# A change to a kernel

A Trainium2 kernel in raw Bass. Each change is traced through the code before it is run; then its result is given, and at the end why.

## The inputs

From the reference program:

~~~python
kernel_name = 'mk_sandwich_d1_jaxref_r8_37ff7d'
~~~

The reference program's inputs, by name, type and shape:

~~~text
L0_attn_x: float32 [2, 1024, 128]
L0_attn_in_proj_w: float32 [512, 128]
L0_attn_conv_w: float32 [256, 4]
L0_attn_conv_b: float32 [256]
L0_attn_x_proj_w: float32 [96, 256]
L0_attn_dt_proj_w: float32 [256, 64]
L0_attn_dt_proj_b: float32 [256]
L0_attn_A_log: float32 [256, 16]
L0_attn_D: float32 [256]
L0_attn_out_proj_w: float32 [128, 256]
L0_attn_c_fc_w: float32 [256, 128]
L0_attn_c_proj_w: float32 [128, 256]
L0_ffn_Ws: float32 [128, 8]
L0_ffn_bs: float32 [8]
L0_ffn_W1: float32 [8, 128, 512]
L0_ffn_b1: float32 [8, 512]
L0_ffn_W2: float32 [8, 512, 128]
L0_ffn_b2: float32 [8, 128]
~~~

## The kernel

This version passes the check below. Parts that the changes do not touch are left out, as marked.

~~~python
from contextlib import ExitStack
import concourse.bass as bass
from concourse import mybir
ALU = mybir.AluOpType
ACT = mybir.ActivationFunctionType
F32 = mybir.dt.float32
BF16 = mybir.dt.bfloat16
I32 = mybir.dt.int32
AX_X = mybir.AxisListType.X
LN_EPS = 1e-05
RMS_EPS = 2.0 ** -23
ONE_BITS = 30
def sandwich_kernel(nc, x, in_w_t, conv_w, conv_b, xp_w_t, dt_w_t, dt_b, a_log, d_skip, out_w_t,
                    fc_w_t, pr_w_t, ws, bs, w1, b1, w2, b2, out):
    B, T, DM = x.shape
    DI = conv_w.shape[0]
    NS = a_log.shape[1]
    TAPS = conv_w.shape[1]
    R = dt_w_t.shape[0]
    E, _, F = w1.shape
    P = 128
    N = B * T
    NT = N // P
    TB = T // P
    CH = 512
    HC = T // CH
    CT = CH // P
    H = DI // P
    XR = R + 2 * NS
    LO = 16
    KSEL = N // E
    SH = KSEL // P
    HI = KSEL // LO
    LOW_HI = P // LO
    FK = F // P
    FH = fc_w_t.shape[1] // P
    RING = 4
    STEP_BITS = 3
    NTHR = 2 ** STEP_BITS - 1
    ROUNDS = ONE_BITS // STEP_BITS
    CLEARED = 48
    NC = B * HC
    NLOADS = 14
    assert E * HI == P and DM == P and H == 2 and HC == 2 and TB == 8 and E * NT == P and SH == 2 and FH == 2 and 2 * NC == 8
    assert NS % RING == 0 and ROUNDS * STEP_BITS == ONE_BITS
    bc_dram = nc.dram_tensor("bc_rows", (B, 2, NS, T), F32, kind="Internal").ap()
    ROW = DM + E
    xb_dram = nc.dram_tensor("ffn_in_rows", (N, ROW), F32, kind="Internal").ap()
    fin_dram = nc.dram_tensor("ffn_sum_rows", (N, DM), F32, kind="Internal").ap()
    with ExitStack() as ctx:
        def sb(name, shape, dt=F32):
            return ctx.enter_context(nc.sbuf_tensor(name, shape, dt))
        def sem(name):
            return ctx.enter_context(nc.semaphore(name))
        win = sb("win", [P, 2 * DI])
        convw = sb("convw", [P, H, TAPS])
        xpw = sb("xpw", [P, H, XR])
# ... lines 58 to 63 left out
        b2r = sb("b2r", [P, E, DM])
# ... lines 65 to 70 left out
        ident = sb("ident", [P, P])
# ... lines 72 to 74 left out
        earlier = sb("earlier_token", [P, P], BF16)
# ... lines 76 to 88 left out
        X = sb("X", [P, NT, DM])
        XA = sb("XA", [P, NT, DM])
        LG = sb("LG", [P, E, NT])
        XC = sb("XC", [P, B, H, T])
        SZ = sb("SZ", [P, B, H, T])
        DT = sb("DT", [P, B, H, T])
        DU = sb("DU", [P, B, H, T])
        DA = sb("DA", [P, 2, H, T])
        DB = sb("DB", [P, RING, H, T])
        BC = sb("BC", [P, RING, 2, T])
        bst = sb("bst", [P, NC, CT, 6])
        mv = sb("mv", [P, NC, CT, 2])
        vv = sb("vv", [P, NC, 2, CT])
        rs = sb("rs", [P, NC, 2, CT])
        DAf = DA[:, :, :, :].rearrange("p r h t -> p (r h t)")
        DBf = DB[:, :, :, :].rearrange("p r h t -> p (r h t)")
        BCf = BC[:, :, :, :].rearrange("p r w t -> p (r w t)")
        def lent(ring, at, *dims):
            n = 1
            for d in dims:
                n *= d
            names = " ".join(f"d{i}" for i in range(len(dims)))
            kw = {f"d{i}": d for i, d in enumerate(dims)}
            v = ring[:, at:at + n]
            return v.rearrange(f"p ({names}) -> p {names}", **kw) if len(dims) > 1 else v
        NX = H * (TAPS - 1 + T)
# ... lines 115 to 118 left out
        tmp1 = [lent(DBf, (2 * b) * H * T, HC, H, CH) for b in range(B)]
        tmp2 = [lent(DBf, (2 * b + 1) * H * T, HC, H, CH) for b in range(B)]
# ... lines 121 to 133 left out
        PT = sb("PT", [P, NT, E])
# ... lines 135 to 147 left out
        BCb = BCf.bitcast(BF16)
        ohh = lent(BCb, 0, NT, E, HI)
        ohl = lent(BCb, NT * E * HI, NT, E, LO)
        ohv = lent(BCb, NT * E * (HI + LO), NT, 2, E, LO)
        reach = lent(DAf.bitcast(BF16), 0, NT, NTHR, E)
        dm = sb("dm", [P, 2, E, LO])
        dv = sb("dv", [P, 2, LO])
        tok = sb("tok", [P, LO])
        spread = sb("spread", [P, LOW_HI, LO])
        idx = sb("idx", [P, E + 2, SH], I32)
        gidx = [sb(f"gidx{i}", [P, SH], I32) for i in range(2)]
        sidx = [sb(f"sidx{i}", [P, SH], I32) for i in range(2)]
        prob = [sb(f"prob{i}", [P, SH]) for i in range(2)]
        w1s = lent(DAf, 1024, 2, F)
        w2s = lent(DAf, 2048, 2, FK, DM)
        xi = [lent(DBf, i * 288, SH, ROW) for i in range(2)]
        xiT = [lent(DBf, 7168 + i * 256, KSEL) for i in range(2)]
        hT = [lent(DBf, 1024 + i * 1024, FK, KSEL) for i in range(2)]
        ost = [lent(DBf, 3072 + i * 256, SH, DM) for i in range(2)]
        NC5 = NT // CT
        bst5 = sb("bst5", [P, NC5, CT, 6])
        mv5 = sb("mv5", [P, NC5, CT, 2])
# ... lines 170 to 174 left out
        PS = ctx.enter_context(nc.psum_tensor("PS", [P, 8, CH], F32))
# ... lines 176 to 182 left out
        s_dtp = sem("dt_product"); s_ex = sem("softplus_parts"); s_e1 = sem("softplus_head"); s_sp = sem("softplus_tail")
# ... lines 184 to 191 left out
        s_xbp = sem("ffn_in_turned"); s_xbt = sem("ffn_in_t"); s_lp = sem("logit_product"); s_lg = sem("logits")
        s_sub = sem("logits_less_max"); s_pe = sem("exp_logits"); s_pr = sem("probs")
        s_cn = sem("counts"); s_ct = sem("counts_summed"); s_rw = sem("row_sums"); s_rt = sem("rows_summed")
        s_gt = [sem(f"gathered{i}") for i in range(2)]
        s_wl = [sem(f"expert_weights{i}") for i in range(2)]
        s_xtu = sem("gathered_turned"); s_xit = sem("gathered_t"); s_hp = sem("w1_product"); s_ge = sem("gelu")
        s_o2 = sem("w2_product"); s_os = sem("expert_out"); s_sc = sem("scattered")
        s_fl = [sem(f"ffn_sum_loaded{i}") for i in range(NC5)]
        s_st5 = sem("ln4_stats"); s_r5 = sem("ln4_scales"); s_res = sem("result"); s_out = sem("stored"); s_pt = sem("probs_by_token"); s_pw = sem("probs_stored"); s_nm = sem("ln4_normed"); s_oh = sem("one_hots"); s_dp = sem("slot_tokens"); s_spd = sem("slot_tokens_spread"); s_ixp = sem("index_product"); s_nb = sem("ln4_shifts")
        s_past = sem("past_a_wait"); s_th = sem("thresholds"); s_gi = sem("gather_indices"); s_si = sem("scatter_indices"); s_v5 = sem("ln4_variances"); s_ab = sem("softplus_abs"); s_eu = sem("softplus_exp")
        convb = vcol[:, NB1:NB1 + 2]
        dtb = vcol[:, NB1 + 2:NB1 + 4]
        dcol = vcol[:, NB1 + 4:NB1 + 6]
# ... lines 205 to 208 left out
        def _(sp):
            for c in range(NC):
                ts = slice(c * CT, (c + 1) * CT)
                sp.dma_start(X[:, ts, :], x_rows[:, ts, :]).then_inc(s_x[c], 16)
                if c == 0:
                    sp.dma_start(win[:, :], in_w_t).then_inc(s_wi, 16)
            loads = [
                (vrows[0:NB1, :], b1.rearrange("e (k p) -> (e k) p", p=P)),
# ... lines 217 to 236 left out
            for b in range(B):
                with sp.Fori(0, NS // RING) as it:
                    s = it * RING
                    for i in range(RING):
                        sp.wait_ge(s_dB, s + (b * NS + i + 1))
                        sp.wait_ge(s_g, s + (b * NS + i + 1))
                        sp.dma_start(BC[:, i, :, :],
                                     bc_dram[b, :, s + i, :].unsqueeze(0).broadcast_to([P, 2, T])
                                     ).then_inc(s_bc[i], 16)
            for c in range(NC):
                sp.wait_ge(s_xb, c + 1)
                sp.dma_start(xb_dram.rearrange("(t p) d -> p t d", p=P)[:, c * CT:(c + 1) * CT, 0:DM],
                             xb[:, c, :, :]).then_inc(s_xw, 16)
            sp.wait_ge(s_pt, 1)
            sp.dma_start(xb_dram.rearrange("(t p) d -> p t d", p=P)[:, :, DM:ROW], PT[:, :, :]).then_inc(s_pw, 16)
            with sp.Fori(0, E // 2) as it:
                e = it * 2
                for u in range(2):
                    sp.wait_ge(s_o2, e + u + 1)
                    sp.dma_start(w1s[:, u, :], w1[e + u, :, :]).then_inc(s_wl[u], 16)
                    sp.dma_start(w2s[:, u, :, :], w2[e + u, :, :].rearrange("(k p) d -> p k d", p=P)
                                 ).then_inc(s_wl[u], 16)
            sp.wait_ge(s_sc, CLEARED + 32 * E)
            for c in range(NC5):
                sp.dma_start(fin[:, c, :, :], fin_dram.rearrange("(t p) d -> p t d", p=P)[:, c * CT:(c + 1) * CT, :]
                             ).then_inc(s_fl[c], 16)
            for c in range(NC5):
                sp.wait_ge(s_res, c + 1)
                sp.dma_start(out_rows[:, c * CT:(c + 1) * CT, :], res[:, c, :, :]).then_inc(s_out, 16)
            sp.wait_ge(s_out, 16 * NC5)
        @block.gpsimd
        def _(pool):
# ... lines 269 to 294 left out
            for t in range(0, NT, 6):
                n = min(6, NT - t)
                pool.dma_start(fin_dram.rearrange("(t p) d -> p t d", p=P)[:, t:t + n, :],
                               zero[:, :].unsqueeze(1).broadcast_to([P, n, DM])).then_inc(s_sc, 16)
            for c in range(NC):
                b, hc = divmod(c, HC)
                n = slice(hc * CH, (hc + 1) * CH)
                pool.wait_ge(s_e1, c + 1)
                pool.tensor_tensor(tmp1[b][:, hc, :, :], DU[:, b, :, n], tmp1[b][:, hc, :, :], ALU.subtract)
                pool.drain()
                pool.wait_ge(s_ex, c + 1)
                pool.tensor_tensor(tmp1[b][:, hc, :, :], tmp1[b][:, hc, :, :], tmp2[b][:, hc, :, :], ALU.add).then_inc(s_sp, 1)
            pool.wait_ge(s_du, HC)
            for b in range(B):
                with pool.Fori(0, NS // RING) as it:
# ... lines 310 to 328 left out
                    pool.tensor_tensor(rs2[:, c, :], vv2[:, c, :], expn[:, 0:CT], ALU.pow).then_inc(scales, 1)
            pool.wait_ge(s_pr, 1)
            pool.tensor_copy(PT[:, :, :], LG[:, :, :].rearrange("p e t -> p t e")).then_inc(s_pt, 1)
            def gather(u, n):
                pool.wait_ge(s_gi, n)
                pool.sem_inc(s_past, 1)
                for j in range(SH):
                    pool.indirect_dma_start(
                        out=xi[u][:, j, :], out_offset=None, in_=xb_dram[:, :],
                        in_offset=bass.IndirectOffsetOnAxis(ap=gidx[u][:, j:j + 1], axis=0)).then_inc(s_gt[u], 16)
            def scatter(e, u):
                pool.wait_ge(s_os, e + (u + 3))
                pool.wait_ge(s_sc, e * 32 + (u * 32 + CLEARED))
                pool.sem_inc(s_past, 1)
                for j in range(SH):
                    pool.indirect_dma_start(
                        out=fin_dram[:, :], out_offset=bass.IndirectOffsetOnAxis(ap=sidx[u][:, j:j + 1], axis=0),
                        in_=ost[u][:, j, :], in_offset=None, compute_op=ALU.add).then_inc(s_sc, 16)
            pool.wait_ge(s_xw, 16 * NC)
            pool.wait_ge(s_sc, CLEARED)
            pool.wait_ge(s_pw, 16)
            for u in range(2):
                gather(u, u + 1)
            with pool.Fori(0, E // 2 - 1) as it:
                e = it * 2
                for u in range(2):
                    gather(u, e + (u + 3))
                for u in range(2):
                    scatter(e, u)
            for u in range(2):
                scatter(E - 2, u)
            for c in range(NT // CT):
                pool.wait_ge(s_st5, c + 1)
                pool.tensor_scalar(vv5[:, c, :], mv5[:, c, :, 1], LN_EPS, None, ALU.add).then_inc(s_v5, 1)
                pool.wait_ge(s_v5, c + 1)
                pool.tensor_tensor(rs5[:, c, :], vv5[:, c, :], expn[:, 0:CT], ALU.pow).then_inc(s_r5, 1)
        @block.scalar
        def _(act):
            act.sem_inc(s_xit, 2)
            act.sem_inc(s_ge, 2)
            for c in range(NC):
                act.wait_ge(s_xtp, c + 1)
                act.copy(xnT[:, c, :], PS[:, 2 * c, :]).then_inc(s_xt, 1)
            for c in range(NC):
                b, hc = divmod(c, HC)
# ... lines 374 to 377 left out
            for c in range(NC):
                b, hc = divmod(c, HC)
                n = slice(hc * CH, (hc + 1) * CH)
                act.wait_ge(s_zp, c + 1)
                act.activation(SZ[:, b, :, n], PS[:, 2 * c:2 * c + 2, :], ACT.Silu).then_inc(s_z, 1)
            for c in range(NC):
                b, hc = divmod(c, HC)
# ... lines 385 to 389 left out
            for c in range(NC):
                act.wait_ge(s_dbp, c + 1)
                act.copy(dbl[0:XR, c, :], PS[0:XR, 2 * c, :]).then_inc(s_db, 1)
            for c in range(NC):
                b, hc = divmod(c, HC)
                n = slice(hc * CH, (hc + 1) * CH)
                act.wait_ge(s_dtp, c + 1)
                for h in range(H):
                    act.activation(tmp2[b][:, hc, h, :], PS[:, 2 * c + h, :], ACT.Abs, bias=dtb[:, h:h + 1])
                    last = act.activation(DT[:, b, h, n], PS[:, 2 * c + h, :], ACT.Relu, bias=dtb[:, h:h + 1])
                last.then_inc(s_ab, 1)
            act.activation(aexp[:, :, :], alog[:, :, :], ACT.Exp).then_inc(s_ae, 1)
            for c in range(NC):
                b, hc = divmod(c, HC)
                n = slice(hc * CH, (hc + 1) * CH)
                act.wait_ge(s_ab, c + 1)
                act.activation(DU[:, b, :, n], tmp2[b][:, hc, :, :], ACT.Exp, scale=-1.0).then_inc(s_eu, 1)
            for c in range(NC):
                b, hc = divmod(c, HC)
                n = slice(hc * CH, (hc + 1) * CH)
                act.wait_ge(s_eu, c + 1)
                act.activation(tmp2[b][:, hc, :, :], DU[:, b, :, n], ACT.Ln, bias=1.0).then_inc(s_ex, 1)
            act.wait_ge(s_an, 1)
            act.wait_ge(s_bw, 16 * NC)
            act.wait_ge(s_du, HC)
            for b in range(B):
                with act.Fori(0, NS // RING) as it:
# ... lines 417 to 429 left out
            for c in range(NC):
                act.wait_ge(s_htp, c + 1)
                act.copy(hnT[:, c, :], PS[:, 2 * c + 1, :]).then_inc(s_ht, 1)
            for c in range(NC):
                act.wait_ge(s_fp, c + 1)
                act.activation(rel[:, c, :, :], PS[:, 2 * c:2 * c + 2, :], ACT.Relu).then_inc(s_re, 1)
            for c in range(NC):
                act.wait_ge(s_xbp, c + 1)
                act.copy(xbT[:, c, :], PS[:, 2 * c + 1, :]).then_inc(s_xbt, 1)
            act.wait_ge(s_sub, 1)
            act.activation(LG[:, :, :], LG[:, :, :], ACT.Exp).then_inc(s_pe, 1)
            with act.Fori(0, E // 2) as it:
                e = it * 2
                for u in range(2):
                    act.wait_ge(s_xtu, e + (u + 1))
                    act.copy(xiT[u][:, :], PS[:, 2 + u, 0:KSEL]).then_inc(s_xit, 1)
                for u in range(2):
                    act.wait_ge(s_hp, e + (u + 1))
                    act.wait_ge(s_o2, e + (u + 1))
                    for k in range(FK):
                        last = act.activation(hT[u][:, k, :], PS[:, 4 + 2 * u + k // 2, (k % 2) * KSEL:(k % 2 + 1) * KSEL],
                                              ACT.Gelu_apprx_tanh, bias=vcol[:, bass.ds(e * FK + (u * FK + k), 1)])
                    last.then_inc(s_ge, 1)
            for c in range(NC5):
                act.wait_ge(s_nb, c + 1)
                act.wait_ge(s_r5, c + 1)
                for j in range(CT):
# ... lines 457 to 460 left out
        def _(dve):
# ... lines 462 to 477 left out
            def layer_stats(rows, c, done):
                for j in range(CT):
                    dve.bn_stats(bst[:, c, j, :], rows(j))
                dve.drain()
                for j in range(CT):
                    last = dve.bn_aggr(mv[:, c, j, :], bst[:, c, j, :])
                last.then_inc(done, 1)
# ... lines 485 to 490 left out
                    last = dve.tensor_scalar(xn[:, c, j, :], X[:, c * CT + j, :], mv[:, c, j, 0:1],
                                             rs[:, c, 1, j:j + 1], ALU.subtract, ALU.mult)
                last.then_inc(s_xn, 1)
            for t in range(NT):
                c, j = divmod(t, CT)
                dve.tensor_scalar(XA[:, t, :], X[:, t, :], mv[:, c, j, 0:1], rs[:, c, 0, j:j + 1], ALU.subtract, ALU.mult)
            dve.wait_ge(s_vt, 1)
            dve.tensor_copy(vcol[:, :], PS[:, 7, 0:NB1 + 6]).then_inc(s_vc, 1)
            dve.wait_ge(s_vc, 1)
# ... lines 500 to 514 left out
                    if k < TAPS - 1:
                        dve.drain()
                last.then_inc(s_cv, 1)
            dve.wait_ge(s_ae, 1)
            dve.tensor_scalar(aneg[:, :, :], aexp[:, :, :], -1.0, None, ALU.mult).then_inc(s_an, 1)
            for c in range(NC):
                b, hc = divmod(c, HC)
                n = slice(hc * CH, (hc + 1) * CH)
                dve.wait_ge(s_eu, c + 1)
                dve.tensor_scalar(tmp1[b][:, hc, :, :], DU[:, b, :, n], 1.0, -1.0, ALU.add, ALU.add).then_inc(s_e1, 1)
            for c in range(NC):
                b, hc = divmod(c, HC)
                n = slice(hc * CH, (hc + 1) * CH)
                dve.wait_ge(s_sp, c + 1)
                dve.tensor_tensor(tmp1[b][:, hc, :, :], tmp1[b][:, hc, :, :], DU[:, b, :, n], ALU.min)
                dve.drain()
                dve.tensor_tensor(DT[:, b, :, n], DT[:, b, :, n], tmp1[b][:, hc, :, :], ALU.add)
                dve.drain()
                dve.tensor_tensor(DU[:, b, :, n], DT[:, b, :, n], XC[:, b, :, n], ALU.mult).then_inc(s_du, 1)
            for b in range(B):
                with dve.Fori(0, NS // RING) as it:
# ... lines 536 to 629 left out
            def ranks(tile_totals, among_tile):
                dve.tensor_copy(tot[:, :, :], tile_totals)
                dve.drain()
                dve.tensor_tensor_scan(flat(run[:, :, :]), flat(fresh[:, :, :]), flat(tot[:, :, :]), 0.0, ALU.mult, ALU.add)
                dve.drain()
                dve.tensor_tensor(rank[:, :, :], run[:, :, :], tot[:, :, :], ALU.subtract)
                dve.drain()
                dve.tensor_tensor(rank[:, :, :], rank[:, :, :], among_tile, ALU.add)
                dve.drain()
# ... lines 639 to 669 left out
            dve.tensor_tensor(ohv[:, :, 1, :, :].rearrange("p t e l -> p t (e l)"),
                              ohl[:, :, :, :].rearrange("p t e l -> p t (e l)"),
                              iota_b[:, 0:NT].unsqueeze(2).broadcast_to([P, NT, E * LO]), ALU.mult).then_inc(s_oh, 1)
            dve.wait_ge(s_dp, 1)
            dve.tensor_tensor(dm[:, :, :, :].rearrange("p v e l -> p v e l"),
# ... lines 675 to 681 left out
            dve.tensor_tensor(spread[:, :, :], tok[:, :].unsqueeze(1).broadcast_to([P, LOW_HI, LO]),
                              of_slot8[:, :].unsqueeze(2).broadcast_to([P, LOW_HI, LO]), ALU.mult).then_inc(s_spd, 1)
            dve.wait_ge(s_ixp, 1)
            dve.memset(idx[:, E:E + 2, :], 0)
            dve.tensor_copy(idx[:, 0:E, :].rearrange("p e j -> p (e j)"), PS[:, 3, 0:E * SH])
            dve.drain()
            for u in range(2):
                dve.tensor_copy(gidx[u][:, :], idx[:, u, :]).then_inc(s_gi, 1)
            with dve.Fori(0, E // 2) as it:
                e = it * 2
                for u in range(2):
                    dve.wait_ge(s_xtu, e + (u + 1))
                    dve.tensor_copy(prob[u][:, :], xi[u][:, :, bass.ds(e + (DM + u), 1)].rearrange("p j o -> p (j o)"))
                    dve.drain()
                    dve.tensor_copy(gidx[u][:, :], idx[:, e + (u + 2), :]).then_inc(s_gi, 1)
                for u in range(2):
                    dve.wait_ge(s_o2, e + (u + 3))
                    dve.wait_ge(s_sc, e * 32 + (u * 32 + CLEARED - 32))
                    for j in range(SH):
                        dve.tensor_tensor(ost[u][:, j, :], PS[:, u, j * DM:(j + 1) * DM], b2r[:, e + u, :], ALU.add)
                    dve.tensor_copy(sidx[u][:, :], idx[:, e + u, :])
                    dve.drain()
                    for j in range(SH):
                        last = dve.tensor_scalar(ost[u][:, j, :], ost[u][:, j, :], prob[u][:, j:j + 1],
                                                 None, ALU.mult)
                    last.then_inc(s_os, 1)
            for c in range(NC5):
                dve.wait_ge(s_fl[c], 16)
# ... lines 710 to 715 left out
            for c in range(NC5):
                dve.wait_ge(s_r5, c + 1)
                dve.scalar_tensor_tensor(nb5[:, c, :], mv5[:, c, :, 0], -1.0, rs5[:, c, :], ALU.mult, ALU.mult).then_inc(s_nb, 1)
            for c in range(NC5):
                dve.wait_ge(s_nm, c + 1)
                dve.tensor_tensor(res[:, c, :, :], fin[:, c, :, :], XA[:, c * CT:(c + 1) * CT, :], ALU.add).then_inc(s_res, 1)
        @block.tensor
        def _(pe):
# ... lines 724 to 745 left out
                    last = pe.matmul(PS[:, 2 * c + h, :], win[:, DI + h * P:DI + (h + 1) * P], xnT[:, c, :],
                                     start=True, stop=True)
                last.then_inc(s_zp, 1)
            for c in range(NC):
                b, hc = divmod(c, HC)
                n = slice(hc * CH, (hc + 1) * CH)
                pe.wait_ge(s_xc, c + 1)
                for h in range(H):
                    last = pe.matmul(PS[0:XR, 2 * c, :], xpw[:, h, :], XC[:, b, h, n], start=(h == 0), stop=(h == H - 1))
                last.then_inc(s_dbp, 1)
            for c in range(NC):
                pe.wait_ge(s_db, c + 1)
                for h in range(H):
                    last = pe.matmul(PS[:, 2 * c + h, :], dtw[:, h * P:(h + 1) * P], dbl[0:R, c, :],
                                     start=True, stop=True)
                last.then_inc(s_dtp, 1)
            pe.wait_ge(s_dd, 1)
            for c in range(NC):
                b, hc = divmod(c, HC)
                pe.wait_ge(s_ab, c + 1)
                for h in range(H):
                    pe.matmul(PS[:, 2 * c + h, :], diagd[:, h, :], XC[:, b, h, hc * CH:(hc + 1) * CH],
                              start=True, stop=False, skip_group_check=True)
            for b in range(B):
# ... lines 770 to 826 left out
            for k in range(2):
                pe.matmul(PS[:, 6, k * P:(k + 1) * P], ones_b[:, :], flat(ge[:, k, :, :]), start=True, stop=True)
            pe.matmul(PS[:, 6, 2 * P:3 * P], earlier[:, :], flat(ge[:, 1, :, :]), start=True, stop=True).then_inc(s_rt, 1)
            pe.wait_ge(s_rw, 2)
            pe.matmul(PS[:, 5, 0:P], ones_b[:, :], flat(sel[:, :, :]), start=True, stop=True)
            pe.matmul(PS[:, 5, P:2 * P], earlier[:, :], flat(sel[:, :, :]), start=True, stop=True).then_inc(s_rt, 1)
            pe.wait_ge(s_oh, 1)
            for t in range(NT):
# ... lines 835 to 837 left out
            pe.wait_ge(s_spd, 1)
            pe.matmul(PS[:, 3, 0:E * SH], spread[:, :, :].rearrange("p a l -> p (a l)"),
                      of_half[:, :, :].rearrange("p e j -> p (e j)"), start=True, stop=True).then_inc(s_ixp, 1)
            with pe.Fori(0, E // 2) as it:
                e = it * 2
                for u in range(2):
                    pe.wait_ge(s_gt[u], e * 16 + 32)
                    pe.wait_ge(s_xit, e + (u + 1))
                    for j in range(SH):
                        last = pe.transpose(PS[:, 2 + u, j * P:(j + 1) * P], xi[u][:, j, 0:DM], ident[:, :])
                    last.then_inc(s_xtu, 1)
                for u in range(2):
                    pe.wait_ge(s_xit, e + (u + 3))
                    pe.wait_ge(s_wl[u], e * 16 + 32)
                    pe.wait_ge(s_ge, e + (u + 1))
                    for k in range(FK):
                        last = pe.matmul(PS[:, 4 + 2 * u + k // 2, (k % 2) * KSEL:(k % 2 + 1) * KSEL],
                                         w1s[:, u, k * P:(k + 1) * P], xiT[u][:, :], start=True, stop=True)
                    last.then_inc(s_hp, 1)
                for u in range(2):
                    pe.wait_ge(s_ge, e + (u + 3))
                    pe.wait_ge(s_os, e + (u + 1))
                    for j in range(SH):
                        o = PS[:, u, j * DM:(j + 1) * DM]
                        for k in range(FK):
                            last = pe.matmul(o, hT[u][:, k, j * P:(j + 1) * P], w2s[:, u, k, :],
                                             start=(k == 0), stop=(k == FK - 1))
                    last.then_inc(s_o2, 1)
_INS = ["x", "in_proj_w", "conv_w", "conv_b", "x_proj_w", "dt_proj_w", "dt_proj_b", "A_log", "D", "out_proj_w",
        "c_fc_w", "c_proj_w"]
_TURNED = {"in_proj_w", "x_proj_w", "dt_proj_w", "out_proj_w", "c_fc_w", "c_proj_w"}
_FFN = ["Ws", "bs", "W1", "b1", "W2", "b2"]
def kernel(**inputs):
# ... lines 871 to 876 left out
    for name in ["L0_attn_" + n for n in _INS] + ["L0_ffn_" + n for n in _FFN]:
# ... lines 878 to 882 left out
        args.append(nc.dram_tensor(f"in_{name}_dram", a.shape, _mybir.dt.from_np(a.dtype), kind="ExternalInput").ap())
    out = nc.dram_tensor("out_0_dram", inputs["L0_attn_x"].shape, _mybir.dt.float32, kind="ExternalOutput").ap()
# ... lines 885 to 888 left out
~~~

## The check

Each version is built for the chip and then run in the instruction-level simulator with its race detector on. The run must end, and the outputs must be finite and agree with the reference within bounds. A version can fail by a data race, a semaphore race, a deadlock, NaN or inf, wrong values, a read of memory that it has not written, or a refusal by the build. The simulator fills memory that was never written with NaN and refuses most reads of bytes that still belong to an earlier tile.

## Change 1, to the kernel above

~~~diff
--- before.py
+++ after.py
@@ -35,11 +35,13 @@
     FK = F // P
     FH = fc_w_t.shape[1] // P
     RING = 4
+    XP = 4
     STEP_BITS = 3
     NTHR = 2 ** STEP_BITS - 1
     ROUNDS = ONE_BITS // STEP_BITS
     CLEARED = 48
     NC = B * HC
+    TAILS = 3
     NLOADS = 14
     assert E * HI == P and DM == P and H == 2 and HC == 2 and TB == 8 and E * NT == P and SH == 2 and FH == 2 and 2 * NC == 8
     assert NS % RING == 0 and ROUNDS * STEP_BITS == ONE_BITS
@@ -149,21 +151,18 @@
         ohh = lent(BCb, 0, NT, E, HI)
         ohl = lent(BCb, NT * E * HI, NT, E, LO)
         ohv = lent(BCb, NT * E * (HI + LO), NT, 2, E, LO)
-        reach = lent(DAf.bitcast(BF16), 0, NT, NTHR, E)
+        reach = lent(BCb, 2 * 6144, NT, NTHR, E)
         dm = sb("dm", [P, 2, E, LO])
         dv = sb("dv", [P, 2, LO])
         tok = sb("tok", [P, LO])
         spread = sb("spread", [P, LOW_HI, LO])
-        idx = sb("idx", [P, E + 2, SH], I32)
-        gidx = [sb(f"gidx{i}", [P, SH], I32) for i in range(2)]
-        sidx = [sb(f"sidx{i}", [P, SH], I32) for i in range(2)]
-        prob = [sb(f"prob{i}", [P, SH]) for i in range(2)]
-        w1s = lent(DAf, 1024, 2, F)
-        w2s = lent(DAf, 2048, 2, FK, DM)
-        xi = [lent(DBf, i * 288, SH, ROW) for i in range(2)]
-        xiT = [lent(DBf, 7168 + i * 256, KSEL) for i in range(2)]
-        hT = [lent(DBf, 1024 + i * 1024, FK, KSEL) for i in range(2)]
-        ost = [lent(DBf, 3072 + i * 256, SH, DM) for i in range(2)]
+        idx = sb("idx", [P, E, SH], I32)
+        w1s = lent(DAf, 0, XP, F)
+        w2s = lent(DAf, XP * F, XP, FK, DM)
+        xi = [lent(DBf, i * SH * ROW, SH, ROW) for i in range(XP)]
+        hT = [lent(DBf, 2048 + i * 1024, FK, KSEL) for i in range(2)]
+        ost = [lent(DBf, 4096 + i * 256, SH, DM) for i in range(2)]
+        xiT = [lent(DBf, 4608 + i * 256, KSEL) for i in range(2)]
         NC5 = NT // CT
         bst5 = sb("bst5", [P, NC5, CT, 6])
         mv5 = sb("mv5", [P, NC5, CT, 2])
@@ -192,13 +191,13 @@
         s_xbp = sem("ffn_in_turned"); s_xbt = sem("ffn_in_t"); s_lp = sem("logit_product"); s_lg = sem("logits")
         s_sub = sem("logits_less_max"); s_pe = sem("exp_logits"); s_pr = sem("probs")
         s_cn = sem("counts"); s_ct = sem("counts_summed"); s_rw = sem("row_sums"); s_rt = sem("rows_summed")
-        s_gt = [sem(f"gathered{i}") for i in range(2)]
-        s_wl = [sem(f"expert_weights{i}") for i in range(2)]
+        s_gt = [sem(f"gathered{i}") for i in range(XP)]
+        s_wl = [sem(f"expert_weights{i}") for i in range(XP)]
         s_xtu = sem("gathered_turned"); s_xit = sem("gathered_t"); s_hp = sem("w1_product"); s_ge = sem("gelu")
         s_o2 = sem("w2_product"); s_os = sem("expert_out"); s_sc = sem("scattered")
         s_fl = [sem(f"ffn_sum_loaded{i}") for i in range(NC5)]
         s_st5 = sem("ln4_stats"); s_r5 = sem("ln4_scales"); s_res = sem("result"); s_out = sem("stored"); s_pt = sem("probs_by_token"); s_pw = sem("probs_stored"); s_nm = sem("ln4_normed"); s_oh = sem("one_hots"); s_dp = sem("slot_tokens"); s_spd = sem("slot_tokens_spread"); s_ixp = sem("index_product"); s_nb = sem("ln4_shifts")
-        s_past = sem("past_a_wait"); s_th = sem("thresholds"); s_gi = sem("gather_indices"); s_si = sem("scatter_indices"); s_v5 = sem("ln4_variances"); s_ab = sem("softplus_abs"); s_eu = sem("softplus_exp")
+        s_th = sem("thresholds"); s_idx = sem("indices"); s_v5 = sem("ln4_variances"); s_ab = sem("softplus_abs"); s_vm = sem("softplus_max"); s_eu = sem("softplus_exp")
         convb = vcol[:, NB1:NB1 + 2]
         dtb = vcol[:, NB1 + 2:NB1 + 4]
         dcol = vcol[:, NB1 + 4:NB1 + 6]
@@ -247,15 +246,17 @@
                 sp.wait_ge(s_xb, c + 1)
                 sp.dma_start(xb_dram.rearrange("(t p) d -> p t d", p=P)[:, c * CT:(c + 1) * CT, 0:DM],
                              xb[:, c, :, :]).then_inc(s_xw, 16)
+            def load_expert(e):
+                sp.dma_start(w1s[:, e % XP, :], w1[e, :, :]).then_inc(s_wl[e % XP], 16)
+                sp.dma_start(w2s[:, e % XP, :, :], w2[e, :, :].rearrange("(k p) d -> p k d", p=P)
+                             ).then_inc(s_wl[e % XP], 16)
+            for e in range(XP):
+                load_expert(e)
             sp.wait_ge(s_pt, 1)
             sp.dma_start(xb_dram.rearrange("(t p) d -> p t d", p=P)[:, :, DM:ROW], PT[:, :, :]).then_inc(s_pw, 16)
-            with sp.Fori(0, E // 2) as it:
-                e = it * 2
-                for u in range(2):
-                    sp.wait_ge(s_o2, e + u + 1)
-                    sp.dma_start(w1s[:, u, :], w1[e + u, :, :]).then_inc(s_wl[u], 16)
-                    sp.dma_start(w2s[:, u, :, :], w2[e + u, :, :].rearrange("(k p) d -> p k d", p=P)
-                                 ).then_inc(s_wl[u], 16)
+            for e in range(XP, E):
+                sp.wait_ge(s_o2, 2 + e - XP + 1)
+                load_expert(e)
             sp.wait_ge(s_sc, CLEARED + 32 * E)
             for c in range(NC5):
                 sp.dma_start(fin[:, c, :, :], fin_dram.rearrange("(t p) d -> p t d", p=P)[:, c * CT:(c + 1) * CT, :]
@@ -296,7 +297,7 @@
                 n = min(6, NT - t)
                 pool.dma_start(fin_dram.rearrange("(t p) d -> p t d", p=P)[:, t:t + n, :],
                                zero[:, :].unsqueeze(1).broadcast_to([P, n, DM])).then_inc(s_sc, 16)
-            for c in range(NC):
+            for c in range(TAILS):
                 b, hc = divmod(c, HC)
                 n = slice(hc * CH, (hc + 1) * CH)
                 pool.wait_ge(s_e1, c + 1)
@@ -329,34 +330,29 @@
                     pool.tensor_tensor(rs2[:, c, :], vv2[:, c, :], expn[:, 0:CT], ALU.pow).then_inc(scales, 1)
             pool.wait_ge(s_pr, 1)
             pool.tensor_copy(PT[:, :, :], LG[:, :, :].rearrange("p e t -> p t e")).then_inc(s_pt, 1)
-            def gather(u, n):
-                pool.wait_ge(s_gi, n)
-                pool.sem_inc(s_past, 1)
+            def gather(e):
                 for j in range(SH):
                     pool.indirect_dma_start(
-                        out=xi[u][:, j, :], out_offset=None, in_=xb_dram[:, :],
-                        in_offset=bass.IndirectOffsetOnAxis(ap=gidx[u][:, j:j + 1], axis=0)).then_inc(s_gt[u], 16)
-            def scatter(e, u):
-                pool.wait_ge(s_os, e + (u + 3))
-                pool.wait_ge(s_sc, e * 32 + (u * 32 + CLEARED))
-                pool.sem_inc(s_past, 1)
+                        out=xi[e % XP][:, j, :], out_offset=None, in_=xb_dram[:, :],
+                        in_offset=bass.IndirectOffsetOnAxis(ap=idx[:, e, j:j + 1], axis=0)).then_inc(s_gt[e % XP], 16)
+            def scatter(e):
+                pool.wait_ge(s_os, 2 + e + 1)
+                pool.wait_ge(s_sc, CLEARED + e * 32)
                 for j in range(SH):
                     pool.indirect_dma_start(
-                        out=fin_dram[:, :], out_offset=bass.IndirectOffsetOnAxis(ap=sidx[u][:, j:j + 1], axis=0),
-                        in_=ost[u][:, j, :], in_offset=None, compute_op=ALU.add).then_inc(s_sc, 16)
+                        out=fin_dram[:, :], out_offset=bass.IndirectOffsetOnAxis(ap=idx[:, e, j:j + 1], axis=0),
+                        in_=ost[e % 2][:, j, :], in_offset=None, compute_op=ALU.add).then_inc(s_sc, 16)
             pool.wait_ge(s_xw, 16 * NC)
             pool.wait_ge(s_sc, CLEARED)
             pool.wait_ge(s_pw, 16)
-            for u in range(2):
-                gather(u, u + 1)
-            with pool.Fori(0, E // 2 - 1) as it:
-                e = it * 2
-                for u in range(2):
-                    gather(u, e + (u + 3))
-                for u in range(2):
-                    scatter(e, u)
-            for u in range(2):
-                scatter(E - 2, u)
+            pool.wait_ge(s_idx, 1)
+            for e in range(XP):
+                gather(e)
+            for e in range(E):
+                scatter(e)
+                if e + XP < E:
+                    pool.wait_ge(s_gt[e % XP], 32)
+                    gather(e + XP)
             for c in range(NT // CT):
                 pool.wait_ge(s_st5, c + 1)
                 pool.tensor_scalar(vv5[:, c, :], mv5[:, c, :, 1], LN_EPS, None, ALU.add).then_inc(s_v5, 1)
@@ -390,25 +386,22 @@
             for c in range(NC):
                 act.wait_ge(s_dbp, c + 1)
                 act.copy(dbl[0:XR, c, :], PS[0:XR, 2 * c, :]).then_inc(s_db, 1)
-            for c in range(NC):
-                b, hc = divmod(c, HC)
-                n = slice(hc * CH, (hc + 1) * CH)
-                act.wait_ge(s_dtp, c + 1)
-                for h in range(H):
-                    act.activation(tmp2[b][:, hc, h, :], PS[:, 2 * c + h, :], ACT.Abs, bias=dtb[:, h:h + 1])
-                    last = act.activation(DT[:, b, h, n], PS[:, 2 * c + h, :], ACT.Relu, bias=dtb[:, h:h + 1])
-                last.then_inc(s_ab, 1)
             act.activation(aexp[:, :, :], alog[:, :, :], ACT.Exp).then_inc(s_ae, 1)
-            for c in range(NC):
-                b, hc = divmod(c, HC)
-                n = slice(hc * CH, (hc + 1) * CH)
-                act.wait_ge(s_ab, c + 1)
-                act.activation(DU[:, b, :, n], tmp2[b][:, hc, :, :], ACT.Exp, scale=-1.0).then_inc(s_eu, 1)
-            for c in range(NC):
-                b, hc = divmod(c, HC)
-                n = slice(hc * CH, (hc + 1) * CH)
-                act.wait_ge(s_eu, c + 1)
-                act.activation(tmp2[b][:, hc, :, :], DU[:, b, :, n], ACT.Ln, bias=1.0).then_inc(s_ex, 1)
+            for b in range(B):
+                for hc in range(HC):
+                    act.wait_ge(s_dtp, b * HC + hc + 1)
+                    for h in range(H):
+                        last = act.activation(tmp2[b][:, hc, h, :], PS[:, 2 * (b * HC + hc) + h, :], ACT.Abs,
+                                              bias=dtb[:, h:h + 1])
+                    last.then_inc(s_ab, 1)
+                for hc in range(HC):
+                    n = slice(hc * CH, (hc + 1) * CH)
+                    act.wait_ge(s_ab, b * HC + hc + 1)
+                    act.activation(DU[:, b, :, n], tmp2[b][:, hc, :, :], ACT.Exp, scale=-1.0).then_inc(s_eu, 1)
+                for hc in range(HC):
+                    n = slice(hc * CH, (hc + 1) * CH)
+                    act.wait_ge(s_eu, b * HC + hc + 1)
+                    act.activation(tmp2[b][:, hc, :, :], DU[:, b, :, n], ACT.Ln, bias=1.0).then_inc(s_ex, 1)
             act.wait_ge(s_an, 1)
             act.wait_ge(s_bw, 16 * NC)
             act.wait_ge(s_du, HC)
@@ -438,18 +431,27 @@
                 act.copy(xbT[:, c, :], PS[:, 2 * c + 1, :]).then_inc(s_xbt, 1)
             act.wait_ge(s_sub, 1)
             act.activation(LG[:, :, :], LG[:, :, :], ACT.Exp).then_inc(s_pe, 1)
-            with act.Fori(0, E // 2) as it:
-                e = it * 2
-                for u in range(2):
+            with act.Fori(0, E // XP) as it:
+                e = it * XP
+                def take_turned(u):
                     act.wait_ge(s_xtu, e + (u + 1))
-                    act.copy(xiT[u][:, :], PS[:, 2 + u, 0:KSEL]).then_inc(s_xit, 1)
-                for u in range(2):
+                    act.copy(xiT[u % 2][:, :], PS[:, 2 + u % 2, 0:KSEL]).then_inc(s_xit, 1)
+                def gelu(u):
                     act.wait_ge(s_hp, e + (u + 1))
                     act.wait_ge(s_o2, e + (u + 1))
                     for k in range(FK):
-                        last = act.activation(hT[u][:, k, :], PS[:, 4 + 2 * u + k // 2, (k % 2) * KSEL:(k % 2 + 1) * KSEL],
+                        last = act.activation(hT[u % 2][:, k, :],
+                                              PS[:, 4 + 2 * (u % 2) + k // 2, (k % 2) * KSEL:(k % 2 + 1) * KSEL],
                                               ACT.Gelu_apprx_tanh, bias=vcol[:, bass.ds(e * FK + (u * FK + k), 1)])
                     last.then_inc(s_ge, 1)
+                take_turned(0)
+                take_turned(1)
+                gelu(0)
+                take_turned(2)
+                gelu(1)
+                take_turned(3)
+                gelu(2)
+                gelu(3)
             for c in range(NC5):
                 act.wait_ge(s_nb, c + 1)
                 act.wait_ge(s_r5, c + 1)
@@ -491,9 +493,6 @@
                     last = dve.tensor_scalar(xn[:, c, j, :], X[:, c * CT + j, :], mv[:, c, j, 0:1],
                                              rs[:, c, 1, j:j + 1], ALU.subtract, ALU.mult)
                 last.then_inc(s_xn, 1)
-            for t in range(NT):
-                c, j = divmod(t, CT)
-                dve.tensor_scalar(XA[:, t, :], X[:, t, :], mv[:, c, j, 0:1], rs[:, c, 0, j:j + 1], ALU.subtract, ALU.mult)
             dve.wait_ge(s_vt, 1)
             dve.tensor_copy(vcol[:, :], PS[:, 7, 0:NB1 + 6]).then_inc(s_vc, 1)
             dve.wait_ge(s_vc, 1)
@@ -515,20 +514,46 @@
                     if k < TAPS - 1:
                         dve.drain()
                 last.then_inc(s_cv, 1)
+            for t in range(NT):
+                c, j = divmod(t, CT)
+                dve.tensor_scalar(XA[:, t, :], X[:, t, :], mv[:, c, j, 0:1], rs[:, c, 0, j:j + 1], ALU.subtract, ALU.mult)
+            def parts(c):
+                b, hc = divmod(c, HC)
+                n = slice(hc * CH, (hc + 1) * CH)
+                dve.wait_ge(s_dtp, c + 1)
+                for h in range(H):
+                    last = dve.tensor_scalar(DT[:, b, h, n], PS[:, 2 * c + h, :], dtb[:, h:h + 1], 0.0, ALU.add, ALU.max)
+                last.then_inc(s_vm, 1)
+            def log_argument(c):
+                b, hc = divmod(c, HC)
+                dve.wait_ge(s_eu, c + 1)
+                dve.tensor_scalar(tmp1[b][:, hc, :, :], DU[:, b, :, hc * CH:(hc + 1) * CH], 1.0, -1.0,
+                                  ALU.add, ALU.add).then_inc(s_e1, 1)
+            parts(0)
+            parts(1)
+            log_argument(0)
+            parts(2)
+            log_argument(1)
+            parts(3)
             dve.wait_ge(s_ae, 1)
             dve.tensor_scalar(aneg[:, :, :], aexp[:, :, :], -1.0, None, ALU.mult).then_inc(s_an, 1)
+            log_argument(2)
+            log_argument(3)
             for c in range(NC):
                 b, hc = divmod(c, HC)
                 n = slice(hc * CH, (hc + 1) * CH)
-                dve.wait_ge(s_eu, c + 1)
-                dve.tensor_scalar(tmp1[b][:, hc, :, :], DU[:, b, :, n], 1.0, -1.0, ALU.add, ALU.add).then_inc(s_e1, 1)
-            for c in range(NC):
-                b, hc = divmod(c, HC)
-                n = slice(hc * CH, (hc + 1) * CH)
-                dve.wait_ge(s_sp, c + 1)
-                dve.tensor_tensor(tmp1[b][:, hc, :, :], tmp1[b][:, hc, :, :], DU[:, b, :, n], ALU.min)
-                dve.drain()
-                dve.tensor_tensor(DT[:, b, :, n], DT[:, b, :, n], tmp1[b][:, hc, :, :], ALU.add)
+                tail = tmp1[b][:, hc, :, :]
+                if c < TAILS:
+                    dve.wait_ge(s_sp, c + 1)
+                else:
+                    dve.tensor_tensor(tail, DU[:, b, :, n], tail, ALU.subtract)
+                    dve.wait_ge(s_ex, c + 1)
+                    dve.drain()
+                    dve.tensor_tensor(tail, tail, tmp2[b][:, hc, :, :], ALU.add)
+                    dve.drain()
+                dve.tensor_tensor(tail, tail, DU[:, b, :, n], ALU.min)
+                dve.drain()
+                dve.tensor_tensor(DT[:, b, :, n], DT[:, b, :, n], tail, ALU.add)
                 dve.drain()
                 dve.tensor_tensor(DU[:, b, :, n], DT[:, b, :, n], XC[:, b, :, n], ALU.mult).then_inc(s_du, 1)
             for b in range(B):
@@ -682,28 +707,18 @@
             dve.tensor_tensor(spread[:, :, :], tok[:, :].unsqueeze(1).broadcast_to([P, LOW_HI, LO]),
                               of_slot8[:, :].unsqueeze(2).broadcast_to([P, LOW_HI, LO]), ALU.mult).then_inc(s_spd, 1)
             dve.wait_ge(s_ixp, 1)
-            dve.memset(idx[:, E:E + 2, :], 0)
-            dve.tensor_copy(idx[:, 0:E, :].rearrange("p e j -> p (e j)"), PS[:, 3, 0:E * SH])
-            dve.drain()
-            for u in range(2):
-                dve.tensor_copy(gidx[u][:, :], idx[:, u, :]).then_inc(s_gi, 1)
-            with dve.Fori(0, E // 2) as it:
-                e = it * 2
-                for u in range(2):
-                    dve.wait_ge(s_xtu, e + (u + 1))
-                    dve.tensor_copy(prob[u][:, :], xi[u][:, :, bass.ds(e + (DM + u), 1)].rearrange("p j o -> p (j o)"))
-                    dve.drain()
-                    dve.tensor_copy(gidx[u][:, :], idx[:, e + (u + 2), :]).then_inc(s_gi, 1)
-                for u in range(2):
+            dve.tensor_copy(idx[:, :, :].rearrange("p e j -> p (e j)"), PS[:, 3, 0:E * SH]).then_inc(s_idx, 1)
+            with dve.Fori(0, E // XP) as it:
+                e = it * XP
+                for u in range(XP):
                     dve.wait_ge(s_o2, e + (u + 3))
                     dve.wait_ge(s_sc, e * 32 + (u * 32 + CLEARED - 32))
-                    for j in range(SH):
-                        dve.tensor_tensor(ost[u][:, j, :], PS[:, u, j * DM:(j + 1) * DM], b2r[:, e + u, :], ALU.add)
-                    dve.tensor_copy(sidx[u][:, :], idx[:, e + u, :])
+                    dve.tensor_tensor(ost[u % 2][:, :, :], PS[:, u % 2, 0:SH * DM].rearrange("p (j d) -> p j d", j=SH),
+                                      b2r[:, e + u, :].unsqueeze(1).broadcast_to([P, SH, DM]), ALU.add)
                     dve.drain()
                     for j in range(SH):
-                        last = dve.tensor_scalar(ost[u][:, j, :], ost[u][:, j, :], prob[u][:, j:j + 1],
-                                                 None, ALU.mult)
+                        last = dve.tensor_scalar(ost[u % 2][:, j, :], ost[u % 2][:, j, :],
+                                                 xi[u][:, j, bass.ds(e + (DM + u), 1)], None, ALU.mult)
                     last.then_inc(s_os, 1)
             for c in range(NC5):
                 dve.wait_ge(s_fl[c], 16)
@@ -746,23 +761,33 @@
                     last = pe.matmul(PS[:, 2 * c + h, :], win[:, DI + h * P:DI + (h + 1) * P], xnT[:, c, :],
                                      start=True, stop=True)
                 last.then_inc(s_zp, 1)
-            for c in range(NC):
-                b, hc = divmod(c, HC)
-                n = slice(hc * CH, (hc + 1) * CH)
+            def x_dbl(c):
+                b, hc = divmod(c, HC)
                 pe.wait_ge(s_xc, c + 1)
+                pe.wait_ge(s_z, c + 1)
                 for h in range(H):
-                    last = pe.matmul(PS[0:XR, 2 * c, :], xpw[:, h, :], XC[:, b, h, n], start=(h == 0), stop=(h == H - 1))
+                    last = pe.matmul(PS[0:XR, 2 * c, :], xpw[:, h, :], XC[:, b, h, hc * CH:(hc + 1) * CH],
+                                     start=(h == 0), stop=(h == H - 1))
                 last.then_inc(s_dbp, 1)
-            for c in range(NC):
+            def dt(c):
                 pe.wait_ge(s_db, c + 1)
                 for h in range(H):
                     last = pe.matmul(PS[:, 2 * c + h, :], dtw[:, h * P:(h + 1) * P], dbl[0:R, c, :],
                                      start=True, stop=True)
                 last.then_inc(s_dtp, 1)
+            x_dbl(0)
+            x_dbl(1)
+            dt(0)
+            x_dbl(2)
+            dt(1)
+            x_dbl(3)
+            dt(2)
+            dt(3)
             pe.wait_ge(s_dd, 1)
             for c in range(NC):
                 b, hc = divmod(c, HC)
                 pe.wait_ge(s_ab, c + 1)
+                pe.wait_ge(s_vm, c + 1)
                 for h in range(H):
                     pe.matmul(PS[:, 2 * c + h, :], diagd[:, h, :], XC[:, b, h, hc * CH:(hc + 1) * CH],
                               start=True, stop=False, skip_group_check=True)
@@ -838,31 +863,42 @@
             pe.wait_ge(s_spd, 1)
             pe.matmul(PS[:, 3, 0:E * SH], spread[:, :, :].rearrange("p a l -> p (a l)"),
                       of_half[:, :, :].rearrange("p e j -> p (e j)"), start=True, stop=True).then_inc(s_ixp, 1)
-            with pe.Fori(0, E // 2) as it:
-                e = it * 2
-                for u in range(2):
-                    pe.wait_ge(s_gt[u], e * 16 + 32)
+            with pe.Fori(0, E // XP) as it:
+                e = it * XP
+                def turn(u):
+                    pe.wait_ge(s_gt[u], e * (32 // XP) + 32)
                     pe.wait_ge(s_xit, e + (u + 1))
                     for j in range(SH):
-                        last = pe.transpose(PS[:, 2 + u, j * P:(j + 1) * P], xi[u][:, j, 0:DM], ident[:, :])
+                        last = pe.transpose(PS[:, 2 + u % 2, j * P:(j + 1) * P], xi[u][:, j, 0:DM], ident[:, :])
                     last.then_inc(s_xtu, 1)
-                for u in range(2):
+                def first_product(u):
                     pe.wait_ge(s_xit, e + (u + 3))
-                    pe.wait_ge(s_wl[u], e * 16 + 32)
+                    pe.wait_ge(s_wl[u], e * (32 // XP) + 32)
                     pe.wait_ge(s_ge, e + (u + 1))
                     for k in range(FK):
-                        last = pe.matmul(PS[:, 4 + 2 * u + k // 2, (k % 2) * KSEL:(k % 2 + 1) * KSEL],
-                                         w1s[:, u, k * P:(k + 1) * P], xiT[u][:, :], start=True, stop=True)
+                        last = pe.matmul(PS[:, 4 + 2 * (u % 2) + k // 2, (k % 2) * KSEL:(k % 2 + 1) * KSEL],
+                                         w1s[:, u, k * P:(k + 1) * P], xiT[u % 2][:, :], start=True, stop=True)
                     last.then_inc(s_hp, 1)
-                for u in range(2):
+                def second_product(u):
                     pe.wait_ge(s_ge, e + (u + 3))
                     pe.wait_ge(s_os, e + (u + 1))
                     for j in range(SH):
-                        o = PS[:, u, j * DM:(j + 1) * DM]
                         for k in range(FK):
-                            last = pe.matmul(o, hT[u][:, k, j * P:(j + 1) * P], w2s[:, u, k, :],
-                                             start=(k == 0), stop=(k == FK - 1))
+                            last = pe.matmul(PS[:, u % 2, j * DM:(j + 1) * DM], hT[u % 2][:, k, j * P:(j + 1) * P],
+                                             w2s[:, u, k, :], start=(k == 0), stop=(k == FK - 1))
                     last.then_inc(s_o2, 1)
+                turn(0)
+                turn(1)
+                first_product(0)
+                first_product(1)
+                turn(2)
+                second_product(0)
+                turn(3)
+                second_product(1)
+                first_product(2)
+                first_product(3)
+                second_product(2)
+                second_product(3)
 _INS = ["x", "in_proj_w", "conv_w", "conv_b", "x_proj_w", "dt_proj_w", "dt_proj_b", "A_log", "D", "out_proj_w",
         "c_fc_w", "c_proj_w"]
 _TURNED = {"in_proj_w", "x_proj_w", "dt_proj_w", "out_proj_w", "c_fc_w", "c_proj_w"}
~~~

### Trace

1. Hunks in order.
 - Constants: `XP = 4`, `TAILS = 3`.
 - Buffers: `reach` moves from `DAf` to `BCb`. `idx` loses two columns, and `gidx`, `sidx`, `prob` go. `w1s`, `w2s`, `xi` get four slots, and `hT`, `ost`, `xiT` get new `DBf` offsets.
 - Semaphores: `s_gt`, `s_wl` become four each. `s_idx`, `s_vm` are new; `s_past`, `s_gi`, `s_si` are removed.
 - SP: experts 0..3 load before `s_pt`, the rest on `s_o2`.
 - Pool: softplus tails for three chunks, gather/scatter unrolled.
 - ACT: softplus per `b`, Relu dropped, expert loop of four.
 - DVE: `XA` pass moved, `parts`/`log_argument` added, tail of chunk 3 added, expert loop of four with probabilities read from `xi`.
 - PE: `x_dbl`/`dt` interleaved, waits on `s_z` and `s_vm` added, expert order changed.

2. Sizes. `SH == 2` gives KSEL=256, so HI=16, E=8, NT=16, N=2048; `TB == 8` gives T=1024, B=2, NC=4. The `hT` stride of 1024 agrees with FK=4, F=512, ROW=136. `DAf` and `DBf` extents are 4096 and 8192 words. `w1s` fills 0..2048 and `w2s` 2048..4096 of `DAf`: exact fit, disjoint. In `DBf`, `xi` is 0..1088, `hT` 2048..4096, `ost` 4096..4608, `xiT` 4608..5120: disjoint. `BCb` has 16384 halves; the one-hots end at 8192 and `reach` runs 12288..13184. In bounds.

3. Do the new offsets meet other borrowed views? Lines 115 to 118, 121 to 133 and 170 to 174 hide other `lent` views. The expert buffers in `DBf` are first written after `s_idx`, `s_xw` and `s_pw`. The early weight loads follow all four `s_xb` waits, and `reach`, the visible later user of `DAf`, was moved away. The printed `tmp1` and `tmp2` lie on the same bytes of `DBf` but are used earlier; no printed line shows an overlap in time, and the hidden views stay an uncertainty.

4. Does the expert pipeline deadlock? `s_xit` and `s_ge` start at 2. The constants of the passing code imply the same for `s_o2` and `s_os`, set in hidden lines. Trip e=0:
 - PE `turn(0)`, `turn(1)` need `s_xit` 1, 2. ACT copies raise it to 3, 4.
 - `first_product(0)`, `(1)` need 3, 4 and `s_ge` 1, 2.
 - `gelu(0)` needs `s_hp` 1, `s_o2` 1, and gives `s_ge` 3. `turn(2)` needs `s_xit` 3, so `take_turned(2)` proceeds.
 - `second_product(0)` needs `s_ge` 3; `turn(3)` needs `s_xit` 4. `gelu(1)` then `take_turned(3)` follow.
 - `first_product(2)` needs `s_xit` 5 and `s_ge` 3; `gelu(2)` needs `s_o2` 3, given by `second_product(0)`.
 - `second_product(2)` needs `s_os` 3, from DVE's first expert.
 At e=4, `turn(0)` needs `s_gt[0]` = 4*8+32 = 64, supplied by `gather(4)` after `scatter(0)`. The last, `turn(3)`, needs `s_gt[3]` 64 from `gather(7)` after `scatter(3)`. No cycle.

5. Slot reuse. `xiT[0]` is rewritten by `take_turned(2)`, after ACT itself waited `s_hp` 1. `hT[0]` is rewritten by `gelu(2)` after `s_o2` 3. Bank 4 is rewritten by `first_product(2)` after `s_ge` 3. Bank 0 is rewritten after `s_os` 3. `ost[0]` for expert 2 waits `s_sc` 64+16=80, which is both DMAs of scatter 0. `w1s[:,0]` for expert 4 waits `s_o2` 3. Each closes on its own wait.

6. Can different increments meet a wait? Each `s_wl` round is two DMAs of 16 and PE waits for the full 32 or 64; the second round starts after PE has used the first. `gather(e + XP)` follows `pool.wait_ge(s_gt[e % XP], 32)`. Scatter e waits `CLEARED + e * 32`, so scatters are serial. DVE's first threshold, 16, is reached only after Pool passed 48 and gathered. The Trainium skill's DMA page, which counts only the full increment as landed, is respected.

7. Is `xi` overwritten under a reader? DVE reads the probability in the multiply that raises `s_os`; `scatter(e)` waits for `s_os` = e+3 before `gather(e+4)`. PE's transposes precede the `s_o2` that DVE waited for. `idx` is written once with `.then_inc(s_idx, 1)` before Pool reads it. Ordered.

8. Softplus data order. `log_argument(3)` writes tail 3; chunks 0..2 bring many drains before `dve.tensor_tensor(tail, DU[:, b, :, n], tail, ALU.subtract)`. The later dependent operations are each separated by a drain. Ln of chunk 3 reads `DU`, and the final multiply into `DU` follows `s_ex` 4. Pool's three tails wait `s_e1` and `s_ex` in ascending order. `DT` comes from `parts`, long drained.

9. Softplus cycles and PE. `x_dbl(c)` waits `s_z` before bank `2c`, `dt(c)` waits `s_db`, and ACT copies all four `dbl` chunks before Abs, which PE can supply without DVE's `parts` or `log_argument`. ACT's Exp does not wait for `parts`, so DVE's `s_eu` waits end. The accumulation that overwrites the banks waits both `s_ab` and `s_vm`.

10. Two readers of one bank. ACT's `ACT.Abs` and DVE's `parts(c)` both read `PS[:, 2 * c + h, :]` after the same `s_dtp` count, with no edge between them. The Trainium skill's PSUM page says two engines reading one bank × quadrant together collide on hardware, reads included. Is that a fault for the check? The two are reads only: no byte is changed by either, and both are ordered against writers on each side. A check on conflicting accesses needs a write; one that applies the bank rule to reads would refuse this. The printed lines do not settle which, so this remains the largest open risk.

11. Operands. `xi[u][:, j, bass.ds(e + (DM + u), 1)]` is a [P,1] fp32 scalar at columns 128..135 of a 136-wide row: in range. The add reads one PSUM tensor and one SBUF broadcast, both [P,2,128], which the page's one-PSUM-input rule permits. `DT` uses a pointer `dtb` and immediate 0.0. `XA` still reads `X`, `mv`, `rs`, and nothing printed changes these between its old and new place. Removed semaphore names do not recur in printed lines.

12. Weighing. No certain failure is found in the counts, slots or values. The riskiest access is DVE's `parts` beside ACT's Abs in one bank; `pe.wait_ge(s_vm, c + 1)` orders it against the next writer, while read against read stays unordered. If the version fails, that bank sharing is likeliest to be met first, then a hidden borrowed view. The forecast is a pass, with real doubt from step 10.

Verdict before the run: it passes the check (chance of passing: 64 in 100).

### Result

The version failed with a data race.

~~~text
PsumBankConflict: PSUM bank conflict (core 0): Activation READ(PS) and the earlier DVE READ(PS) both use PSUM bank 0, partitions 0-31, and nothing orders them: the earlier instruction is DVE instruction #119 and engine Activation is only synchronized with DVE instructions through #102.
Prior Instruction I-1133 : DVE TensorScalarPtr wait:S[dt_product]>=1 out=[dt.float32@DT_set:[[4096, 128], [1, 512]]] in=[dt.float32@PS_set:[[4096, 128], [1, 512]], dt.float32@vcol_set+34:[[38, 128], [1, 1]], 0] op0=AluOpType.add reverse0=False op1=AluOpType.max reverse1=False apply_transpose=False is_tensor_scalar_addr=False is_scalar_tensor_tensor=False is_tensor_tensor_scan=False negate_second_output=False 
Current Instruction I-592 : ACT Activation wait:S[dt_product]>=1 out=[dt.float32@DB_set+2048:[[8192, 128], [1, 512]]] in=[dt.float32@PS_set:[[4096, 128], [1, 512]], dt.float32@vcol_set+34:[[38, 128], [1, 1]], 1, 0] func=ActivationFunctionType.Abs 
~~~

## Trying a fix

Step 10 found this: the message's DVE TensorScalarPtr is `parts`, the Activation is `ACT.Abs`, both behind `dt_product` 1 in bank 0. The reads need an order; `parts(c)` waiting on `s_ab` supplies it for both banks of each chunk and leaves ACT free of DVE.

~~~diff
--- before.py
+++ after.py
@@ -522,4 +522,5 @@
                 n = slice(hc * CH, (hc + 1) * CH)
                 dve.wait_ge(s_dtp, c + 1)
+                dve.wait_ge(s_ab, c + 1)
                 for h in range(H):
                     last = dve.tensor_scalar(DT[:, b, h, n], PS[:, 2 * c + h, :], dtb[:, h:h + 1], 0.0, ALU.add, ALU.max)
~~~

`s_ab` rises on the second Abs of a chunk, so DVE reads banks 2c and 2c+1 after ACT has left them, and PE still waits for `s_vm`. ACT's Abs, Exp and Ln need nothing from `parts`, so the new wait closes no cycle. What remains is the chance that a hidden borrowed view meets the early weight loads in `DAf` or the new `DBf` offsets; a pass is more likely than not. Chance of passing: 75 in 100.

The patched version passed the check.

The run confirms that ordering DVE's read behind ACT's cures the fault; it was not run on a chip. What it gives up includes the overlap of `parts(c)` with ACT's Abs of the same chunk; the split of the work stays. The kept `dve.wait_ge(s_dtp, c + 1)` is implied by `s_ab` and could go, as could PE's wait on `s_ab` beside `s_vm`. The printed lines show no second place to mend.

## Why change 1 failed

The rule that decides the case comes from the run's message and from the Trainium skill's PSUM page: two engines on one bank × quadrant need an order, reads against reads included. Before the change ACT did both Abs and Relu, so a single queue read the bank.

A chip would be harmed where the two streams overlap: the page measures read against read raising `PSUM_COLLISION`, with wrong data for the readers. That overlap on this kernel is not run.

The trace in hindsight. Step 10 found the exact pair and the missing edge, then went wrong in weighing it: "A check on conflicting accesses needs a write". That was assumed. The PSUM page cited in the same step includes read against read, so the two identical `s_dtp` waits were good reason to forecast a failure before the run. Calling the matter unsettled left step 12 forecasting a pass.

On these two readers, step 9 looked only at whether PE's accumulation waited for both. `pe.wait_ge(s_ab, c + 1)` and `pe.wait_ge(s_vm, c + 1)` order the readers against the next writer and do nothing between the readers.

Step 12's other doubt, a hidden borrowed view, is not supported: the patched version keeps those offsets and passed.

To carry over. When ScalarE and VectorE both access one PSUM bank in the same 32-partition quadrant, look for an order from one to the other, by a semaphore directly or through another engine, even if both only read; a shared wait on the producing matmul orders neither against the other.
